# A change to a kernel

A Trainium2 kernel in raw Bass. Each change is traced through the code before it is run; then its result is given, and at the end why.

## The inputs

The reference program's inputs, by name, type and shape:

~~~text
x: float32 [4, 512, 512]
ctx_512: float32 [4, 512, 128]
mask_SxS2_bk1: bool [512, 512]
mask_BxS2_bf0: bool [4, 512]
L0_xattn_Wq: float32 [128, 128]
L0_xattn_bq: float32 [128]
L0_xattn_Wk: float32 [128, 128]
L0_xattn_bk: float32 [128]
L0_ffn_router_w: float32 [512, 8]
L0_ffn_gate_up_w: float32 [8, 512, 512]
L0_ffn_down_w: float32 [8, 256, 512]
L0_ffn_shared_gate_w: float32 [512, 256]
L0_ffn_shared_up_w: float32 [512, 256]
L0_ffn_shared_down_w: float32 [256, 512]
~~~

## The kernel

This version passes the check below. Parts that the changes do not touch are left out, as marked.

~~~python
import numpy as np
import concourse.bass as bass
from concourse import mybir
from contextlib import ExitStack
P = 128
B, S, D, H = 4, 512, 512, 128
T = B * S
TILES = T // P
RT = S // P
KC = D // P
E, K, I = 8, 2, 256
IC = I // P
SHARED = 0
CH = 2
ROUTED = (K * T + E * (P - 1)) // P
JOBS = TILES + ROUTED
EPS = 1e-5
SCALING = float(H) ** -0.5
# ... lines 19 to 21 left out
XS = 4
X2S = 6
TS = 3
LAG = 2
AHEAD = 2
ROW = D + E
CHUNKS = 3 * (E + 1)
EARLY = 3 * (E - 1)
NC = K * TILES
CAREFUL = 8
READY = EARLY + 1
LAST = CHUNKS - 3
FIRST = TILES - LAG
# ... lines 35 to 41 stand in the diff
    xn_dram = nc.dram_tensor("xn_rows", (T, ROW), f32, kind="Internal").ap()
    xn_t = xn_dram.rearrange("(t p) d -> t p d", p=P)
    stack = ExitStack()
    with stack:
        def sem(name):
            return stack.enter_context(nc.semaphore(name))
# ... lines 48 to 54 stand in the diff
            offset = top_of[0]
            top_of[0] = (offset + int(np.prod(shape[1:])) * size[dt] + 31) // 32 * 32
            assert top_of[0] <= nc.sbuf_usable_end
            return at(offset, name, shape, dt)
        def here():
            return top_of[0]
        gu_hi_at = here()
        gu_hi = new("gu_hi", [P, E + 1, KC, 2 * I], f32r)
        dn_hi_at = here()
        dn_hi = new("dn_hi", [P, E + 1, IC, D], f32r)
        gu_lo_at = here()
        gu_lo = new("gu_lo", [P, E + 1, KC, 2 * I], bf16)
        dn_lo_at = here()
        dn_lo = new("dn_lo", [P, E + 1, IC, D], bf16)
        ctx_in = at(gu_hi_at + 6 * 8192, "ctx_in", [P, TILES, H])
        qkT = at(gu_hi_at + 7 * 8192, "qkT", [P, 2 * T])
        ctxT = at(dn_hi_at + 6 * 4096, "ctxT", [P, 2, S])
        mask_pen = at(dn_hi_at + 7 * 4096, "mask_pen", [P, RT, S], bf16)
        kpad_pen = at(dn_hi_at + 8 * 4096, "kpad_pen", [P, B, S], bf16)
        mask_in = at(gu_lo_at + 6 * 4096, "mask_in", [P, RT, S], u8)
        kpad_in = at(gu_lo_at + 6 * 4096 + 2048, "kpad_in", [P, B, S], u8)
        xn = at(gu_lo_at + 7 * 4096, "xn", [P, XS, D])
        wqk = at(dn_lo_at + 6 * 2048, "wqk", [P, 2, H])
        wqkT = at(dn_lo_at + 6 * 2048 + 1024, "wqkT", [P, 2, H])
        pen = at(dn_lo_at + 7 * 2048, "pen", [P, XS, S], bf16)
        x_hi_at = here()
        x_hi = new("x_hi", [P, TS, KC, P], f32r)
        x_lo_at = here()
# ... lines 83 to 85 left out
        h = new("h", [P, 2, I])
        h_hi = new("h_hi", [P, 2, IC, P], f32r)
        h_lo = new("h_lo", [P, 2, IC, P], f32r)
        h_bf = new("h_bf", [P, 2, IC, P], bf16)
        stage = new("stage", [P, 3, CH, D])
        x2_at = here()
        x2 = new("x2", [P, X2S, D])
        xin_at = here()
        xin = new("xin", [P, XS, D])
        new("xg_end", [P, XS * E])
        y = at(x2_at, "y", [P, XS, D])
        xg = at(xin_at, "xg", [P, XS, ROW])
        arena = [x2_at + XS * D * 4]
        def old(name, shape, dt=f32):
            offset = arena[0]
            arena[0] = (offset + int(np.prod(shape[1:])) * size[dt] + 31) // 32 * 32
            assert arena[0] <= xin_at + XS * D * 4
            return at(offset, name, shape, dt)
        oh = old("oh", [P, K, TILES * E])
        eq_at = arena[0]
        eq = old("eq", [P, TILES, E])
        lgs = old("lgs", [P, TILES, E])
# ... lines 108 to 132 stand in the diff
        jgather = new("jgather", [P, ROUTED], i32)
        jscatter = new("jscatter", [P, ROUTED], i32)
        jneed = new("jneed", [P, XS - 1, ROUTED], i32)
        efl = new("efl", [P, ROUTED])
        ohs = at(x_bf_at + 1024, "ohs", [P, (TILES + 2) * E], bf16)
        p8 = at(x_bf_at + 1024 + 288, "p8", [P, TILES, E])
        top = new("top", [P, K, TILES])
        best = new("best", [P, TILES])
        pexp = new("pexp", [P, TILES, E])
# ... lines 142 to 151 stand in the diff
        rw_lo = new("rw_lo", [P, KC, E], bf16)
        bqk = new("bqk", [P, 2])
        mhalf = new("mhalf", [P, 2])
        bn = new("bn", [P, XS, 2, 6])
        mv = new("mv", [P, XS, 2, 2])
# ... lines 157 to 163 left out
        rinv = new("rinv", [P, XS])
        spent = new("spent", [P, 1])
        zeros = at(x2_at + (X2S - 1) * D * 4, "zeros", [P, D])
        qT = qkT[:, 0:T]
        kT = qkT[:, T:2 * T]
# ... lines 169 to 185 stand in the diff
        ld_w, ld_b, ld_ctx0, ld_ctx, ld_mask, ld_rw = (
            sem("ld_w"), sem("ld_b"), sem("ld_ctx0"), sem("ld_ctx"), sem("ld_mask"), sem("ld_rw"))
        ld_x, ld_st, st_xn, st_y = sems("ld_x"), sems("ld_st", 3), sems("st_xn"), sems("st_y", X2S)
        gt_xg, add_y = sems("gt_xg"), sems("add_y")
        st_trash, st_p8 = sem("st_trash"), sem("st_p8")
        c_ident, c_half, c_table, zero_s = sem("c_ident"), sem("c_half"), sem("c_table"), sem("zero_s")
        hi_s, lo_s, lolast_s, rwhi_s, rwlo_s = sem("hi_s"), sem("lo_s"), sem("lolast_s"), sem("rwhi_s"), sem("rwlo_s")
        bq_ready, wT_ps, wT_ready, ctxT_ps, ctxT_ready, proj_ps, proj_ready = (
            sem("bq_ready"), sem("wT_ps"), sem("wT_ready"), sem("ctxT_ps"), sem("ctxT_ready"), sem("proj_ps"),
            sem("proj_ready"))
        pen_ready, pen_s = sem("pen_ready"), sem("pen_s")
        score_ps, raw_s, max_s, nbias_s, exp_s, rinv_s, x2_s = (
            sem("score_ps"), sem("raw_s"), sem("max_s"), sem("nbias_s"), sem("exp_s"), sem("rinv_s"), sem("x2_s"))
        bn1_s, bn2_s, mv1_s, mv2_s, ve_s, rstd_s, nrstd_s, nmr_s, xn_s = (
            sem("bn1_s"), sem("bn2_s"), sem("mv1_s"), sem("mv2_s"), sem("ve_s"), sem("rstd_s"), sem("nrstd_s"), sem("nmr_s"), sem("xn_s"))
        xT_ps, xhi_s, xbf_s, xlo_s, logit_ps = (
            sem("xT_ps"), sem("xhi_s"), sem("xbf_s"), sem("xlo_s"), sem("logit_ps"))
# ... lines 203 to 211 stand in the diff
        dn_src = down_w.rearrange("e (k p) d -> e p k d", p=P)
        def third(pair, c):
            place, i = c // 3, c % 3
            return pair[0][:, place, CH * i:CH * (i + 1), :] if i < 2 else pair[1][:, place]
        def chunks(s):
# ... lines 217 to 222 left out
        def _(sp):
# ... lines 224 to 231 left out
            for i in range(2):
                for half, w in enumerate((sg_w, su_w)):
                    sp.dma_start(stage[:, i, :, half * I:(half + 1) * I],
# ... lines 235 to 238 left out
            def weights(c):
                expert, i = c // 3 - 1, c % 3
                sp.wait_ge(lo_s, c - 2)
                src = gu_src[expert, :, CH * i:CH * (i + 1), :] if i < 2 else dn_src[expert]
                sp.dma_start(stage[:, i], src).then_inc(ld_st[i], 16)
# ... lines 244 to 246 left out
            def xn_store(t):
                sp.wait_ge(xn_s, t + 1)
                sp.dma_start(xn_t[t][:, 0:D], xn[:, t % XS, :]).then_inc(st_xn[t % XS], 16)
# ... lines 250 to 263 left out
            sp.wait_ge(p8_s, 2)
            sp.dma_start(xn_dram.rearrange("(t p) d -> p t d", p=P)[:, :, D:ROW], p8[:]).then_inc(st_p8, 16)
# ... lines 266 to 270 left out
        def _(pool):
            steps = [0]
            def then(ins):
                steps[0] += 1
                ins.then_inc(pool_step, 1)
                pool.wait_ge(pool_step, steps[0])
            g = nc.gpsimd
            def iota(dst, pattern, base_, mult):
                return g.iota(dst, pattern=pattern, base=base_, channel_multiplier=mult,
                              allow_small_or_imprecise_dtypes=True)
            then(g.memset(ident[:], 0.0))
            g.affine_select(out=ident[:], in_=ident[:], compare_op=ALU.not_equal, fill=1.0, base=0,
                            pattern=[[-1, P]], channel_multiplier=1).then_inc(c_ident, 1)
            g.memset(mhalf[:], -0.5).then_inc(c_half, 1)
            pool.wait_ge(c_half, 1)
            def inv_std(r, first, end, number):
                g.tensor_scalar(ve[:, r, first:end], mv[:, r, first:end, 1], EPS, None, ALU.add).then_inc(ve_s, 1)
                pool.wait_ge(ve_s, number)
                g.tensor_tensor(rstd[:, r, first:end], ve[:, r, first:end], mhalf[:, first:end], ALU.pow).then_inc(rstd_s, 1)
            def negated_std(t):
                r = (t - AHEAD) % XS
                g.tensor_scalar(nrstd[:, r:r + 1], rstd[:, r, 1:2], -1.0, None, ALU.mult).then_inc(nrstd_s, 1)
# ... lines 293 to 295 left out
            def pair_inv_std(s):
# ... lines 297 to 301 left out
                if s < TILES - 1:
                    g.tensor_scalar(nmr[:, s % XS:s % XS + 1], mv[:, s % XS, 0, 0:1], rstd[:, s % XS, 0:1], -1.0,
                                    ALU.mult, ALU.mult).then_inc(nmr_s, 1)
                if BIAS <= s + AHEAD < TILES:
                    negated_std(s + AHEAD)
            def penalty(t):
                if t >= XS:
                    pool.wait_ge(max_s, t - XS + 1)
                g.tensor_tensor(pen[:, t % XS, :], mask_pen[:, t % RT, :], kpad_pen[:, t // RT, :],
                                ALU.add).then_inc(pen_s, 1)
            def low_part(c):
                pool.wait_ge(hi_s, c + 1)
                g.tensor_tensor(third((gu_lo, dn_lo), c), stage[:, c % 3], third((gu_hi, dn_hi), c).bitcast(f32),
                                ALU.subtract).then_inc(lo_s, 1)
# ... lines 316 to 322 left out
            g.dma_start(out_t[TILES:TILES + XS].rearrange("r p d -> p r d"),
                        zeros[:].unsqueeze(1).to_broadcast([P, XS, D])).then_inc(st_trash, 16)
# ... lines 325 to 332 left out
            for s in range(TILES):
# ... lines 334 to 341 left out
                    low_part(c)
                if s == 4:
                    iota(idx8[:], [[-1, E]], E, 0)
                    iota(k128[:], [[P, TILES]], 0, 0)
                    iota(iotap[:], [[1, P]], 0, 0)
# ... lines 347 to 358 stand in the diff
                    g.affine_select(out=triangle[:], in_=triangle[:], compare_op=ALU.is_gt, fill=0.0, base=0,
                                    pattern=[[1, P]], channel_multiplier=-1).then_inc(c_table, 1)
            pool.wait_ge(pexp_s, TILES)
            g.tensor_scalar(p8[:], pexp[:], BIG, 1.0, ALU.min, ALU.add).then_inc(p8_s, 1)
            def gather(n):
                r = n % XS
                if n < TILES + XS:
                    pool.wait_ge(table_s, 1)
                else:
                    pool.wait_ge(h_s, n - XS + 1)
                g.indirect_dma_start(
                    out=xg[:, r, :], out_offset=None, in_=xn_dram,
                    in_offset=bass.IndirectOffsetOnAxis(ap=jgather[:, n - TILES:n - TILES + 1], axis=0),
                    bounds_check=T - 1).then_inc(gt_xg[r], 16)
            def needed(n, d):
                return pool.value_load(jneed[0:1, d - 1, n - TILES:n - TILES + 1], min_val=16,
                                       max_val=16 * (ROUTED // XS + 1))
            def scatter(n):
                r, turn = n % XS, (n - TILES) // XS
                first = n < TILES + 2 * XS - 1
                need = [] if first else [needed(n, d) for d in range(1, XS)]
                pool.wait_ge(y_s, n + 1)
                for d in range(1, XS):
                    if not first:
                        pool.wait_ge(add_y[(n - d) % XS], need[d - 1])
                    elif n - d >= TILES:
                        pool.wait_ge(add_y[(n - d) % XS], 16 * ((n - d - TILES) // XS + 1))
                g.indirect_dma_start(
                    out=out, out_offset=bass.IndirectOffsetOnAxis(ap=jscatter[:, n - TILES:n - TILES + 1], axis=0),
                    in_=y[:, r, :], in_offset=None, bounds_check=T + XS * P - 1, compute_op=ALU.add).then_inc(add_y[r], 16)
# ... lines 389 to 398 left out
            pool.wait_ge(scatter_s, 1)
            pool.wait_ge(need_s, XS - 1)
# ... lines 401 to 407 left out
        def _(act):
# ... lines 409 to 415 left out
            def ctx_copy(b):
# ... lines 417 to 419 left out
                a.copy(ctxT[:, b % 2, :], ps_ctxT[:]).then_inc(ctxT_ready, 1)
            def projections(b):
                for w, dst in enumerate((qT, kT)):
# ... lines 423 to 425 left out
            def expo(s):
                if s >= BIAS:
                    act.wait_ge(nrstd_s, s + 1 - BIAS)
                    act.wait_ge(max_s, s + 1)
                    a.mul(nbias[:, s % XS:s % XS + 1], rowmax[:, s % XS:s % XS + 1],
# ... lines 431 to 434 left out
            def high_part(c):
                act.wait_ge(ld_st[c % 3], 16 * (c // 3 + (2 if c % 3 < 2 else 1)))
                a.copy(third((gu_hi, dn_hi), c), stage[:, c % 3]).then_inc(hi_s, 1)
            def half_tanh(n):
# ... lines 439 to 441 left out
                a.activation(h[:, n % 2, :], ps_g(n)[:, 0:I], ACT.Tanh, scale=0.5).then_inc(act_s, 1)
            def x_high(n):
                act.wait_ge(xT_ps, n + 1)
                if n >= TS:
                    act.wait_ge(g_ps, n - TS + 1)
                    act.wait_ge(logit_ps, min(n - TS + 1, TILES))
                a.copy(x_hi[:, n % TS], rows_T(n)).then_inc(xhi_s, 1)
                a.copy(x_bf[:, n % TS], rows_T(n)).then_inc(xbf_s, 1)
            def h_high(n):
# ... lines 451 to 457 stand in the diff
                act.wait_ge(logit_ps, t + 1)
                a.activation(pexp[:, t, :], ps_logit[:, E * t:E * (t + 1)], ACT.Exp, scale=-1.0).then_inc(pexp_s, 1)
            def normal(s):
                act.wait_ge(nmr_s, s + 1)
# ... lines 462 to 467 left out
            a.copy(wqkT[:].rearrange("p w o -> p (w o)"), ps_wT[:, 0:2 * H]).then_inc(wT_ready, 1)
            ctx_copy(0)
            act.wait_ge(ld_b, 32)
            a.mul(bqk[:, 0:1], bqk[:, 0:1], SCALING).then_inc(bq_ready, 1)
# ... lines 472 to 475 left out
            a.copy(rw_hi[:], rw[:]).then_inc(rwhi_s, 1)
# ... lines 477 to 503 left out
            chosen_exp(FIRST - 1)
            h_high(FIRST - 1)
            x_high(TILES - 1)
            chosen_exp(TILES - 2)
            late_high(EARLY + 1)
            late_high(EARLY + 2)
            act.wait_ge(lgs_s, 2)
            chosen_exp(TILES - 1)
            half_tanh(TILES - 2)
# ... lines 513 to 527 stand in the diff
                act.wait_ge(hT_ps, n - 1)
                a.activation(h[:, n % 2, :], ps_g(n)[:, 0:I], ACT.Silu,
                             scale=xg[:, n % XS, bass.ds(e + (D - 1), 1)]).then_inc(act_s, 1)
            h_high(TILES - 2)
            h_high(TILES - 1)
            x_high(TILES)
            act.wait_ge(expert_s, 1)
# ... lines 535 to 544 left out
        def _(dve):
# ... lines 546 to 560 left out
            def raw_scores(t):
                dve.wait_ge(score_ps, t + 1)
                dve.wait_ge(mv1_s, t + 1)
                v.scalar_tensor_tensor(ps_score[t % 2][:], xin[:, t % XS, :], mv[:, (t - AHEAD) % XS, 1, 0:1],
                                       ps_score[t % 2][:], ALU.subtract, ALU.mult).then_inc(raw_s, 1)
            def mask_and_max(t):
                dve.wait_ge(raw_s, t + 1)
                dve.wait_ge(pen_s, t + 1)
                v.tensor_tensor_reduce(out=ps_score[t % 2][:], in0=ps_score[t % 2][:], in1=pen[:, t % XS, :], scale=1.0,
                                       scalar=MASKED / 2, op0=ALU.add, op1=ALU.max,
                                       accum_out=rowmax[:, t % XS:t % XS + 1]).then_inc(max_s, 1)
            def neg_max(t):
                dve.wait_ge(max_s, t + 1)
                dve.wait_ge(rstd_s, t + 1)
                v.tensor_scalar(nbias[:, t % XS:t % XS + 1], rowmax[:, t % XS:t % XS + 1],
                                rstd[:, (t - AHEAD) % XS, 1:2], -1.0, ALU.mult, ALU.mult).then_inc(nbias_s, 1)
# ... lines 577 to 579 left out
            def residual(t):
# ... lines 581 to 583 left out
                elif t == X2S - 1:
                    dve.wait_ge(st_trash, 16)
                v.scalar_tensor_tensor(x2[:, t % X2S, :], ps_score[t % 2][:], rinv[:, t % XS:t % XS + 1],
                                       xin[:, t % XS, :], ALU.mult, ALU.add).then_inc(x2_s, 1)
            def x_low(n):
                dve.wait_ge(xbf_s, n + 1)
                if n >= TS:
                    dve.wait_ge(g_ps, n - TS + 1)
                    dve.wait_ge(logit_ps, min(n - TS + 1, TILES))
                v.tensor_tensor(x_lo[:, n % TS], rows_T(n), x_hi[:, n % TS].bitcast(f32), ALU.subtract).then_inc(xlo_s, 1)
            def h_low(n):
# ... lines 595 to 601 stand in the diff
                v.scalar_tensor_tensor(h[:, n % 2, :], h[:, n % 2, :], 1.0, ps_g(n)[:, 0:I], ALU.add,
                                       ALU.mult).then_inc(sm_s, 1)
                dve.wait_ge(sm_s, n + 1)
                v.scalar_tensor_tensor(h[:, n % 2, :], ps_g(n)[:, I:2 * I], 0.5, h[:, n % 2, :], ALU.mult,
                                       ALU.mult).then_inc(h_s, 1)
            def y_shared(n):
                dve.wait_ge(y_ps, n + 1)
                dve.wait_ge(xn_s, n + 1)
                v.tensor_tensor(x2[:, n % X2S, :], ps_y(n)[:], x2[:, n % X2S, :], ALU.add).then_inc(y_s, 1)
            dve.wait_ge(ld_mask, 32)
            v.tensor_scalar(mask_pen[:], mask_in[:], MASKED, None, ALU.mult).then_inc(pen_ready, 1)
            x_stats(0)
            x_mean(0)
            v.tensor_scalar(kpad_pen[:], kpad_in[:], MASKED, None, ALU.mult).then_inc(pen_ready, 1)
# ... lines 616 to 618 left out
            v.tensor_tensor(rw_lo[:], rw[:], rw_hi[:].bitcast(f32), ALU.subtract).then_inc(rwlo_s, 1)
            for s in range(TILES):
# ... lines 621 to 625 left out
                if j >= 0:
                    x_low(j)
                if s + AHEAD < TILES:
                    x_stats(s + AHEAD)
                if j >= 1:
                    h_low(j - 1)
# ... lines 632 to 640 left out
                if s < TILES - 1:
                    x2_stats(s)
                    if j >= 1:
                        y_shared(j - 1)
                    x2_mean(s)
            steps = [0]
            def then(ins):
                steps[0] += 1
                ins.then_inc(dve_step, 1)
                dve.wait_ge(dve_step, steps[0])
            def wide(column, shape):
                return column.unsqueeze(2).to_broadcast(shape)
            def fetch(part, first, end):
                dve.wait_ge(logit_ps, end)
                if part == 0:
                    dve.wait_ge(pexp_s, end)
                    dve.wait_ge(st_y[(TILES - X2S) % X2S], stored_y(TILES - X2S))
                else:
                    dve.wait_ge(pexp_s, end - 1)
                    dve.wait_ge(st_y[(TILES - X2S + 1) % X2S], stored_y(TILES - X2S + 1))
                v.tensor_copy(lgs[:, first:end, :].rearrange("p t e -> p (t e)"), ps_logit[:, E * first:E * end]).then_inc(lgs_s, 1)
                dve.wait_ge(lgs_s, part + 1)
            def choose(k, first, end):
                n = end - first
                src = lgs[:, first:end, :]
                ids = idx8[:].unsqueeze(1).to_broadcast([P, n, E])
                chosen = oh[:, k].rearrange("p (t e) -> p t e", e=E)[:, first:end, :]
                then(v.tensor_reduce(top[:, k, first:end], src, X, ALU.max))
                then(v.tensor_tensor(eq[:, first:end, :], src, wide(top[:, k, first:end], [P, n, E]), ALU.is_equal))
                then(v.tensor_tensor(eq[:, first:end, :], eq[:, first:end, :], ids, ALU.mult))
                then(v.tensor_reduce(best[:, first:end], eq[:, first:end, :], X, ALU.max))
# ... lines 672 to 682 stand in the diff
                dve.wait_ge(st_xn[t % XS], stored_xn(t - XS))
                dve.wait_ge(xT_ps, t - XS + 1)
                v.tensor_scalar(xn[:, t % XS, :], x2[:, t % X2S, :], mv[:, t % XS, 0, 0:1], rstd[:, t % XS, 0:1],
                                ALU.subtract, ALU.mult).then_inc(xn_s, 1)
            def weights_of_choices():
                dve.wait_ge(p8_s, 1)
                v.reciprocal(p8[:], p8[:]).then_inc(p8_s, 1)
# ... lines 690 to 702 stand in the diff
                    then(v.tensor_reduce(slot[:], both2[:].rearrange("p k (t e) -> p (k t) e", e=E), X, ALU.add))
                v.tensor_scalar(job[:], slot[:], 7, None, ALU.logical_shift_right)
                then(v.tensor_scalar(row[:], slot[:], P - 1, None, ALU.bitwise_and))
                then(v.tensor_copy(jobf[:], job[:]))
                v.tensor_copy(rowf[:], row[:]).then_inc(row_s, 1)
# ... lines 708 to 725 stand in the diff
            def scatter_waits():
                for d in range(1, XS):
# ... lines 728 to 740 stand in the diff
                    dve.wait_ge(st_xn[t % XS], stored_xn(t))
                    dve.wait_ge(xT_ps, t + 1)
                else:
                    dve.wait_ge(max_s, TILES)
# ... lines 745 to 779 stand in the diff
                e = dve.value_load(jexpert[0:1, n - TILES:n - TILES + 1], min_val=1, max_val=E)
                dve.wait_ge(act_s, n + 1)
                v.scalar_tensor_tensor(h[:, n % 2, :], ps_g(n)[:, I:2 * I], xg[:, n % XS, bass.ds(e + (D - 1), 1)],
                                       h[:, n % 2, :], ALU.mult, ALU.mult).then_inc(h_s, 1)
            def y_routed(n):
# ... lines 785 to 790 left out
            x_low(TILES)
            for n in range(TILES, JOBS):
                if n > TILES:
                    h_low(n - 1)
# ... lines 795 to 797 left out
                if n + 1 < JOBS:
                    x_low(n + 1)
                if n > TILES:
                    y_routed(n - 1)
            h_low(JOBS - 1)
            y_routed(JOBS - 1)
        @block.tensor
        def _(pe):
            tn = nc.tensor
            def ctx_transpose(b):
# ... lines 808 to 810 left out
                for r in range(RT):
                    last = tn.transpose(ps_ctxT[:, r * P:(r + 1) * P], ctx_in[:, b * RT + r, :], ident[:])
                last.then_inc(ctxT_ps, 1)
            def projections(b):
# ... lines 815 to 817 left out
                for w in range(2):
                    if b:
                        pe.wait_ge(proj_ready, 2 * b - 1 + w)
                    tn.matmul(ps_proj[w][:], wqkT[:, w, :], ctxT[:, b % 2, :], start=True, stop=True).then_inc(proj_ps, 1)
# ... lines 822 to 827 left out
            def xn_transpose(t):
                pe.wait_ge(xn_s, t + 1)
                if t:
                    pe.wait_ge(xbf_s, t)
                    pe.wait_ge(xlo_s, t)
                for k in range(KC):
                    last = tn.transpose(ps_xT[0][:, k * P:(k + 1) * P], xn[:, t % XS, k * P:(k + 1) * P], ident[:])
                last.then_inc(xT_ps, 1)
            def logits(t):
                if t == 0:
                    pe.wait_ge(rwlo_s, 1)
                else:
                    pe.wait_ge(pexp_s, t)
# ... lines 841 to 847 left out
                for k in range(KC):
                    last = tn.matmul(dst, x_hi[:, t % TS, k, :], rw_hi[:, k, :], start=False, stop=(k == KC - 1))
                last.then_inc(logit_ps, 1)
# ... lines 851 to 864 left out
            def logit_product(t, i):
                dst = ps_logit[:, E * t:E * (t + 1)]
                x_part = x_hi if i < KC else x_lo
                last = tn.matmul(dst, x_part[:, t % TS, i % KC, :], rw_hi[:, i % KC, :], start=(i == 0),
                                 stop=(i == 2 * KC - 1))
                if i < KC:
                    tn.matmul(dst, x_bf[:, t % TS, i, :], rw_lo[:, i, :], start=False, stop=False)
                if i == 2 * KC - 1:
                    last.then_inc(logit_ps, 1)
            def gate_up_low_and_logits(n, e):
                pe.wait_ge(pexp_s, n)
                pe.wait_ge(xbf_s, n + 1)
                for k in range(KC):
                    logit_product(n, k)
                    tn.matmul(ps_g(n)[:], x_bf[:, n % TS, k, :], gu_lo[:, e, k, :], start=False, stop=False)
            def down_and_logits(n, e, t):
# ... lines 881 to 883 left out
                for c in range(IC):
                    tn.matmul(ps_y(n)[:], h_hi[:, n % 2, c, :], dn_hi[:, e, c, :], start=(c == 0), stop=False)
                pe.wait_ge(hbf_s, n + 1)
                for c in range(IC):
                    logit_product(t, KC + c)
                    tn.matmul(ps_y(n)[:], h_bf[:, n % 2, c, :], dn_lo[:, e, c, :], start=False, stop=False)
                pe.wait_ge(hlo_s, n + 1)
                for c in range(IC):
                    last = tn.matmul(ps_y(n)[:], h_lo[:, n % 2, c, :], dn_hi[:, e, c, :], start=False, stop=(c == IC - 1))
                last.then_inc(y_ps, 1)
                for k in range(IC, KC):
                    logit_product(t, KC + k)
            def gate_up_rest(n, e):
                pe.wait_ge(xlo_s, n + 1)
                for k in range(KC):
                    last = tn.matmul(ps_g(n)[:], x_lo[:, n % TS, k, :], gu_hi[:, e, k, :], start=False, stop=(k == KC - 1))
# ... lines 900 to 910 stand in the diff
                if n == FIRST - 1:
                    pe.wait_ge(x2_s, TILES)
                elif n >= FIRST:
                    pe.wait_ge(y_s, n - 1)
                elif n:
                    pe.wait_ge(y_s, n)
                for c in range(IC):
                    tn.matmul(ps_y(n)[:], h_hi[:, n % 2, c, :], dn_hi[:, e, c, :], start=(c == 0), stop=False)
                pe.wait_ge(hbf_s, n + 1)
                for c in range(IC):
                    tn.matmul(ps_y(n)[:], h_bf[:, n % 2, c, :], dn_lo[:, e, c, :], start=False, stop=False)
                pe.wait_ge(hlo_s, n + 1)
                for c in range(IC):
# ... lines 924 to 930 stand in the diff
                    tn.matmul(ps_rank[:, d * E:], ones[:], ohs[:, E:(TILES + 2 - d) * E], start=False, stop=False)
                last = tn.matmul(ps_rank, triangle[:], ohs[:, E:], start=False, stop=True)
                last.then_inc(rank_ps, 1)
            def job_rows(part):
# ... lines 935 to 942 stand in the diff
                    tn.transpose(bank[2][:, 0:P], ident[:], ident[:])
            pe.wait_ge(c_ident, 1)
            pe.wait_ge(ld_w, 32)
            for w in range(2):
                last = tn.transpose(ps_wT[:, w * H:(w + 1) * H], wqk[:, w, :], ident[:])
            last.then_inc(wT_ps, 1)
# ... lines 949 to 952 left out
            for s in range(TILES):
# ... lines 954 to 960 left out
                if j >= 0:
                    gate_up_high(j, SHARED)
                    if 1 <= j < FIRST - 1:
                        gate_up_low_and_logits(j, SHARED)
                    else:
                        gate_up_low(j, SHARED)
                if s + 1 < TILES:
                    scores(s + 1)
                if j >= 0:
                    gate_up_rest(j, SHARED)
                if s >= 1:
                    xn_transpose(s - 1)
                if 1 <= j < FIRST - 1:
                    down_and_logits(j - 1, SHARED, j)
                elif j >= 1:
                    down(j - 1, SHARED)
                if 0 <= j < FIRST - 1:
                    h_transpose(j)
                if j == 0:
# ... lines 980 to 1008 stand in the diff
                if n > TILES + 1:
                    pe.wait_ge(xbf_s, n - 1)
                    pe.wait_ge(xlo_s, n - 1)
                elif n == TILES:
                    pe.wait_ge(xbf_s, TILES)
                    pe.wait_ge(xlo_s, TILES)
                for k in range(KC):
                    last = tn.transpose(ps_xT[n % 2][:, k * P:(k + 1) * P], xg[:, n % XS, k * P:(k + 1) * P], ident[:])
                last.then_inc(xT_ps, 1)
            pe.wait_ge(expert_s, 1)
            x_transpose(TILES)
            before = None
            for n in range(TILES, JOBS):
# ... lines 1022 to 1029 left out
                if n > TILES:
                    h_transpose(n - 1)
# ... lines 1032 to 1035 left out
                if n > TILES:
                    down(n - 1, before)
                before = e
            h_transpose(JOBS - 1)
# ... lines 1040 to 1056 left out
~~~

## The check

Each version is built for the chip and then run in the instruction-level simulator with its race detector on. The run must end, and the outputs must be finite and agree with the reference within bounds. A version can fail by a data race, a semaphore race, a deadlock, NaN or inf, wrong values, a read of memory that it has not written, or a refusal by the build. The simulator fills memory that was never written with NaN and refuses most reads of bytes that still belong to an earlier tile. The race detector takes semaphore waits and drains, with what follows from them, as order. Queue order serves between TensorE's matmuls and transposes, except in the row-tile case below; on another engine it does not order a compute instruction's write after an earlier compute instruction's read, whatever the distance. It also counts as data races, when nothing orders them, two engines on one PSUM bank and 32-partition quadrant, reads included; two matmuls from different row tiles of one tiling mode into one bank and quadrant; and two Pool instructions in which different Q7 cores both read or both write the same 16 partitions, the cores being counted from each operand's start partition. A wait on an engine's compute instruction covers its earlier compute instructions. Most reads of SBUF or PSUM bytes last written under another tensor's name are refused, padding included.

## Change 1, to the kernel above

~~~diff
--- before.py
+++ after.py
@@ -35,7 +35,7 @@
 BIAS = 7
 def build(nc, x, ctx, mask, kpad, wq, bq, wk, bk, router_w, gate_up_w, down_w, sg_w, su_w, sd_w, out):
     f32r = mybir.dt.float32r
-    f32, bf16, i32, u8 = mybir.dt.float32, mybir.dt.bfloat16, mybir.dt.int32, mybir.dt.uint8
+    f32, bf16, f16, i32, u8 = mybir.dt.float32, mybir.dt.bfloat16, mybir.dt.float16, mybir.dt.int32, mybir.dt.uint8
     ALU, ACT, X = mybir.AluOpType, mybir.ActivationFunctionType, mybir.AxisListType.X
     x_t = x.rearrange("b (r p) d -> (b r) p d", p=P)
     out_t = out.rearrange("(t p) d -> t p d", p=P)
@@ -48,7 +48,7 @@
         def sems(name, n=XS):
             return [sem(f"{name}{i}") for i in range(n)]
         top_of = [(nc.sbuf_base + 31) // 32 * 32]
-        size = {f32: 4, f32r: 4, bf16: 2, i32: 4, u8: 1}
+        size = {f32: 4, f32r: 4, bf16: 2, f16: 2, i32: 4, u8: 1}
         def at(offset, name, shape, dt=f32):
             return nc.alloc_sbuf_tensor_at(name, shape, dt, offset=offset, align_bytes=32)
         def new(name, shape, dt=f32):
@@ -108,25 +108,24 @@
         both = at(eq_at, "both", [P, K, TILES * E])
         both2_at = arena[0]
         both2 = old("both2", [P, K, TILES * E])
-        amap = at(both2_at, "amap", [P, 2, ROUTED])
-        tok = at(both2_at + 320, "tok", [P, ROUTED])
-        hole = at(both2_at + 480, "hole", [P, ROUTED])
+        hole = at(both2_at, "hole", [P, ROUTED])
+        as_large = at(both2_at, "as_large", [P, 2, E, E])
         place = old("place", [P, TILES, E])
         other = at(arena[0], "other", [P, XS - 1, ROUTED])
+        larger = at(arena[0], "larger", [P, 2, E, E])
         cmp = old("cmp", [P, E, TILES])
         ecmp = old("ecmp", [P, ROUTED, E], bf16)
-        G = old("G", [P, NC, ROUTED], bf16)
-        R = old("R", [P, NC, 2, ROUTED], bf16)
-        OB = [at(x_hi_at + 2048, "OB0", [P, NC // 4, P], bf16), at(x_lo_at + 2048, "OB1", [P, NC // 4, P], bf16)]
+        G = old("G", [P, NC, ROUTED], f16)
+        rowf = old("rowf", [P, NC])
+        OB = at(gu_hi_at + 8 * 8192, "OB", [P, NC, P], f16)
         ident = new("ident", [P, P])
         ones = new("ones", [P, P], bf16)
         triangle = new("triangle", [P, P], bf16)
-        iotap = new("iotap", [P, P], bf16)
+        iotap = new("iotap", [P, P], f16)
         idx8 = new("idx8", [P, E])
         k128 = new("k128", [P, TILES])
         jcol = new("jcol", [P, ROUTED])
         jlow = new("jlow", [P, CAREFUL], i32)
-        tok1 = new("tok1", [P, 1])
         pidx = new("pidx", [P, ROUTED + 1])
         turns16 = new("turns16", [P, ROUTED + 1])
         jexpert = new("jexpert", [P, ROUTED], i32)
@@ -142,10 +141,12 @@
         slot = new("slot", [P, NC], i32)
         job = new("job", [P, NC], i32)
         row = new("row", [P, NC], i32)
-        rowf = new("rowf", [P, NC], bf16)
-        jobf = new("jobf", [P, NC], bf16)
-        jcolb = new("jcolb", [P, ROUTED], bf16)
-        ntile = [new(f"ntile{i}", [P, 4 + E]) for i in range(4)]
+        jobf = new("jobf", [P, NC], f16)
+        tokens = new("tokens", [P, NC])
+        below = new("below", [P, E, E])
+        jcolb = new("jcolb", [P, ROUTED], f16)
+        ntile = new("ntile", [P, 4 + E])
+        ends = new("ends", [P, E])
         base = new("base", [P, E])
         rw = new("rw", [P, KC, E])
         rw_hi = new("rw_hi", [P, KC, E], f32r)
@@ -169,17 +170,18 @@
         bank = [stack.enter_context(nc.psum_tensor(f"bank{i}", [P, 512], f32)) for i in range(8)]
         ps_score = bank[0:2]
         ps_xT = bank[2:4]
-        ps_hT = bank[5]
         ps_wT = bank[3]
         ps_ctxT = bank[4]
         ps_proj = bank[5:7]
         ps_logit = bank[7][:, 0:TILES * E]
         ps_rank = bank[7][:, TILES * E:(2 * TILES + 1) * E]
-        ps_map = bank[7][:, (2 * TILES + 1) * E:(2 * TILES + 1) * E + 2 * ROUTED]
+        ps_map = bank[7][:, (2 * TILES + 1) * E:(2 * TILES + 1) * E + ROUTED]
         def ps_g(n):
             return bank[0] if n >= TILES - 1 and n % 2 else bank[4]
         def ps_y(n):
             return bank[1] if n >= FIRST - 1 and n % 2 else bank[6]
+        def ps_hT(n):
+            return bank[7] if n == TILES - 1 else bank[5]
         def rows_T(n):
             src = ps_xT[n % 2 if n >= TILES else 0]
             return src[:].rearrange("p (k t) -> p k t", k=KC)
@@ -203,9 +205,9 @@
         g_ps, act_s, sm_s, h_s, hT_ps, hhi_s, hbf_s, hlo_s, y_ps, y_s = (
             sem("g_ps"), sem("act_s"), sem("sm_s"), sem("h_s"), sem("hT_ps"), sem("hhi_s"), sem("hbf_s"), sem("hlo_s"),
             sem("y_ps"), sem("y_s"))
-        lgs_s, pexp_s, p8_s, ohs_s, rank_ps, G_s, R0_s, R1_s, OB_s, map_ps, map_s, expert_s, row_s, table_s, scatter_s, need_s = (
-            sem("lgs_s"), sem("pexp_s"), sem("p8_s"), sem("ohs_s"), sem("rank_ps"), sem("G_s"), sem("R0_s"), sem("R1_s"),
-            sem("OB_s"), sem("map_ps"), sem("map_s"), sem("expert_s"), sem("row_s"), sem("table_s"), sem("scatter_s"), sem("need_s"))
+        lgs_s, pexp_s, p8_s, oh_s, ohs_s, rank_ps, G_s, OB_s, map_ps, expert_s, row_s, table_s, scatter_s, need_s = (
+            sem("lgs_s"), sem("pexp_s"), sem("p8_s"), sem("oh_s"), sem("ohs_s"), sem("rank_ps"), sem("G_s"),
+            sem("OB_s"), sem("map_ps"), sem("expert_s"), sem("row_s"), sem("table_s"), sem("scatter_s"), sem("need_s"))
         pool_step, dve_step = sem("pool_step"), sem("dve_step")
         block = stack.enter_context(nc.Block())
         gu_src = gate_up_w.rearrange("e (k p) f -> e p k f", p=P)
@@ -347,12 +349,14 @@
                 if s == 5:
                     iota(jcol[:], [[1, ROUTED]], 0, 0)
                     iota(jcolb[:], [[1, ROUTED]], 0, 0)
-                    iota(tok1[:], [[0, 1]], 1, 1)
+                    iota(tokens[:], [[0, K], [P, TILES]], 1, 1)
                 if s == 6:
                     iota(turns16[:], [[16, (ROUTED + 1) // XS], [0, XS]], 0, 0)
                     iota(pidx[:], [[0, (ROUTED + 1) // XS], [P, XS]], T + 1, 1)
-                    for i in range(4):
-                        g.memset(ntile[i][:], 0.0)
+                    g.memset(ntile[:], 0.0)
+                    then(g.memset(below[:], 1.0))
+                    g.affine_select(out=below[:], in_=below[:], compare_op=ALU.is_gt, fill=0.0, base=0,
+                                    pattern=[[1, E], [-1, E]], channel_multiplier=0)
                 if s == 7:
                     g.memset(ones[:], 1.0)
                     then(g.memset(triangle[:], 1.0))
@@ -451,7 +455,7 @@
                 act.wait_ge(hT_ps, n + 1)
                 if n >= 2:
                     act.wait_ge(y_ps, n - 1)
-                bank_ = ps_hT[:, 0:I].rearrange("p (c t) -> p c t", c=IC)
+                bank_ = ps_hT(n)[:, 0:I].rearrange("p (c t) -> p c t", c=IC)
                 a.copy(h_hi[:, n % 2], bank_).then_inc(hhi_s, 1)
                 a.copy(h_bf[:, n % 2], bank_).then_inc(hbf_s, 1)
             def chosen_exp(t):
@@ -513,15 +517,8 @@
             half_tanh(TILES - 1)
             act.wait_ge(c_half, 1)
             a.activation(spent[:], mhalf[:, 0:1], ACT.Silu)
-            act.wait_ge(G_s, 1)
-            for t in range(TILES):
-                last = a.mul(R[:].rearrange("p (k t) m j -> p k t m j", k=K)[:, :, t, 1, :],
-                             G[:].rearrange("p (k t) j -> p k t j", k=K)[:, :, t, :], float(P * t))
-                if t % (TILES // 2) == TILES // 2 - 1:
-                    last.then_inc(R0_s, 1)
+            act.wait_ge(map_ps, 4)
             late_high(EARLY + 3)
-            act.wait_ge(map_ps, 4)
-            a.copy(amap[:].rearrange("p a j -> p (a j)"), ps_map).then_inc(map_s, 1)
             def silu(n):
                 e = act.value_load(jexpert[0:1, n - TILES:n - TILES + 1], min_val=1, max_val=E)
                 act.wait_ge(g_ps, n + 1)
@@ -595,7 +592,7 @@
                 dve.wait_ge(hbf_s, n + 1)
                 if n >= 2:
                     dve.wait_ge(y_ps, n - 1)
-                v.tensor_tensor(h_lo[:, n % 2], ps_hT[:, 0:I].rearrange("p (c t) -> p c t", c=IC),
+                v.tensor_tensor(h_lo[:, n % 2], ps_hT(n)[:, 0:I].rearrange("p (c t) -> p c t", c=IC),
                                 h_hi[:, n % 2].bitcast(f32), ALU.subtract).then_inc(hlo_s, 1)
             def gated_shared(n):
                 dve.wait_ge(act_s, n + 1)
@@ -672,11 +669,29 @@
                 then(v.tensor_tensor(chosen, ids, wide(best[:, first:end], [P, n, E]), ALU.is_equal))
                 if k == 0:
                     then(v.scalar_tensor_tensor(src, chosen, -BIG, src, ALU.mult, ALU.add))
-            def chosen_sum():
+            def sum_of_choices(first, end):
+                v.tensor_tensor(ohs[:, (first + 1) * E:(end + 1) * E], oh[:, 0, first * E:end * E], oh[:, 1, first * E:end * E],
+                                ALU.add).then_inc(ohs_s, 1)
+            def clear_ends():
                 dve.wait_ge(g_ps, FIRST)
+                dve.wait_ge(logit_ps, FIRST)
                 v.memset(ohs[:, 0:E], 0.0)
                 v.memset(ohs[:, (TILES + 1) * E:], 0.0)
-                v.tensor_tensor(ohs[:, E:(TILES + 1) * E], oh[:, 0], oh[:, 1], ALU.add).then_inc(ohs_s, 1)
+            def choose_both(first, end):
+                n = end - first
+                src = lgs[:, first:end, :]
+                seen = src.unsqueeze(2).to_broadcast([P, n, E, E])
+                own = src.unsqueeze(3).to_broadcast([P, n, E, E])
+                v.tensor_tensor(larger[:], seen, own, ALU.is_gt)
+                then(v.tensor_tensor(as_large[:], seen, own, ALU.is_ge))
+                then(v.tensor_tensor(as_large[:], as_large[:], below[:].unsqueeze(1).to_broadcast([P, n, E, E]), ALU.mult))
+                then(v.tensor_tensor(larger[:], larger[:], as_large[:], ALU.max))
+                then(v.tensor_reduce(eq[:, first:end, :], larger[:], X, ALU.add))
+                v.tensor_scalar(ohs[:, (first + 1) * E:(end + 1) * E].rearrange("p (t e) -> p t e", e=E),
+                                eq[:, first:end, :], float(K), None, ALU.is_lt).then_inc(ohs_s, 1)
+                for k in range(K):
+                    v.tensor_scalar(oh[:, k].rearrange("p (t e) -> p t e", e=E)[:, first:end, :], eq[:, first:end, :],
+                                    float(k), None, ALU.is_equal).then_inc(oh_s, 1)
             def last_normal():
                 t = TILES - 1
                 dve.wait_ge(rstd_s, t + AHEAD + 1)
@@ -690,13 +705,12 @@
             def count():
                 dve.wait_ge(rank_ps, 1)
                 then(v.tensor_tensor(cmp[:], wide(ps_rank[:, TILES * E:], [P, E, TILES]), k128[:].unsqueeze(1).to_broadcast([P, E, TILES]), ALU.is_gt))
-                then(v.tensor_reduce(ntile[0][:, 4:], cmp[:], X, ALU.add))
-                for i, d in enumerate((1, 2, 4)):
-                    then(v.tensor_tensor(ntile[i + 1][:, 4:], ntile[i][:, 4:], ntile[i][:, 4 - d:4 - d + E], ALU.add))
-                then(v.tensor_tensor(base[:], ntile[3][:, 4:], ntile[0][:, 4:], ALU.subtract))
+                then(v.tensor_reduce(ntile[:, 4:], cmp[:], X, ALU.add))
+                then(v.tensor_tensor_scan(base[:], ones[:, 0:E], ntile[:, 3:3 + E], 0.0, ALU.mult, ALU.add))
                 then(v.scalar_tensor_tensor(place[:], base[:].unsqueeze(1).to_broadcast([P, TILES, E]), float(P),
                                             ps_rank[:, 0:TILES * E].rearrange("p (t e) -> p t e", e=E), ALU.mult, ALU.add))
             def place_of_choice():
+                dve.wait_ge(oh_s, K)
                 then(v.tensor_tensor(both2[:], oh[:], place[:].rearrange("p t e -> p (t e)").unsqueeze(1).to_broadcast(
                     [P, K, TILES * E]), ALU.mult))
                 with nc.allow_low_precision("whole numbers"):
@@ -708,18 +722,15 @@
             def job_of_choice():
                 v.tensor_tensor(G[:], wide(jobf[:], [P, NC, ROUTED]), jcolb[:].unsqueeze(1).to_broadcast([P, NC, ROUTED]),
                                 ALU.is_equal).then_inc(G_s, 1)
-                dve.wait_ge(G_s, 1)
-                v.tensor_scalar(R[:, :, 0, :], G[:], tok1[:], None, ALU.mult).then_inc(R1_s, 1)
             def row_of_choice(part):
-                n = NC // 4
-                if part >= 2:
-                    dve.wait_ge(map_ps, part - 1)
                 dve.wait_ge(row_s, 1)
-                v.tensor_tensor(OB[part % 2][:], iotap[:].unsqueeze(1).to_broadcast([P, n, P]),
-                                wide(rowf[:, part * n:(part + 1) * n], [P, n, P]), ALU.is_equal).then_inc(OB_s, 1)
+                for i in range(part * NC // 4, (part + 1) * NC // 4):
+                    last = v.tensor_scalar(OB[:, i, :], iotap[:], rowf[:, i:i + 1], tokens[:, i:i + 1], ALU.is_equal, ALU.mult)
+                last.then_inc(OB_s, 1)
             def job_experts():
+                then(v.tensor_tensor(ends[:], base[:], ntile[:, 4:], ALU.add))
                 then(v.tensor_tensor(ecmp[:], wide(jcol[:], [P, ROUTED, E]),
-                                     ntile[3][:, 4:].unsqueeze(1).to_broadcast([P, ROUTED, E]), ALU.is_ge))
+                                     ends[:].unsqueeze(1).to_broadcast([P, ROUTED, E]), ALU.is_ge))
                 then(v.tensor_reduce(efl[:], ecmp[:], X, ALU.add))
                 then(v.tensor_scalar(jexpert[:], efl[:], float(E - 1), 1.0, ALU.min, ALU.add))
                 v.tensor_scalar(jlow[:], jexpert[:, 0:CAREFUL], 3.0, 3.0, ALU.mult, ALU.add).then_inc(expert_s, 1)
@@ -728,13 +739,13 @@
                     then(v.tensor_tensor(other[:, d - 1, d:], efl[:, d:], efl[:, 0:ROUTED - d], ALU.not_equal))
                     v.scalar_tensor_tensor(jneed[:, d - 1, d:], other[:, d - 1, d:], 16.0, turns16[:, 0:ROUTED - d],
                                            ALU.mult, ALU.add).then_inc(need_s, 1)
-            def tables():
-                dve.wait_ge(map_s, 1)
-                then(v.tensor_tensor(tok[:], amap[:, 0], amap[:, 1], ALU.add))
-                v.tensor_scalar(jgather[:], tok[:], -1.0, 0.0, ALU.add, ALU.max).then_inc(table_s, 1)
-                then(v.tensor_scalar(hole[:], tok[:], 0.0, None, ALU.is_equal))
+            def rows_to_gather():
+                dve.wait_ge(map_ps, 4)
+                v.tensor_scalar(jgather[:], ps_map, -1.0, 0.0, ALU.add, ALU.max).then_inc(table_s, 1)
+            def rows_to_scatter():
+                then(v.tensor_scalar(hole[:], ps_map, 0.0, None, ALU.is_equal))
                 then(v.tensor_tensor(hole[:], hole[:], pidx[:, 0:ROUTED], ALU.mult))
-                v.scalar_tensor_tensor(jscatter[:], tok[:], -1.0, hole[:], ALU.add, ALU.add).then_inc(scatter_s, 1)
+                v.scalar_tensor_tensor(jscatter[:], ps_map, -1.0, hole[:], ALU.add, ALU.add).then_inc(scatter_s, 1)
             def last_low(c):
                 if c % 3 < 2:
                     t = TILES - 2 + c % 3
@@ -745,35 +756,34 @@
                 dve.wait_ge(hi_s, c + 1)
                 v.tensor_tensor(third((gu_lo, dn_lo), c), stage[:, c % 3], third((gu_hi, dn_hi), c).bitcast(f32),
                                 ALU.subtract).then_inc(lolast_s, 1)
+            last_normal()
+            x_low(TILES - 2)
             fetch(0, 0, FIRST)
-            x_low(TILES - 2)
-            last_normal()
             choose(0, 0, FIRST)
-            h_low(FIRST - 1)
             x_low(TILES - 1)
             choose(1, 0, FIRST)
+            clear_ends()
+            sum_of_choices(0, FIRST)
             fetch(1, FIRST, TILES)
-            choose(0, FIRST, TILES)
-            choose(1, FIRST, TILES)
-            chosen_sum()
+            choose_both(FIRST, TILES)
             weights_of_choices()
             count()
             place_of_choice()
             job_of_choice()
-            row_of_choice(0)
-            row_of_choice(1)
-            row_of_choice(2)
-            row_of_choice(3)
-            job_experts()
-            tables()
+            for part in range(4):
+                row_of_choice(part)
+            rows_to_gather()
+            h_low(FIRST - 1)
             gated_shared(TILES - 2)
+            rows_to_scatter()
             gated_shared(TILES - 1)
             y_shared(FIRST - 2)
+            job_experts()
             h_low(TILES - 2)
+            y_shared(FIRST - 1)
+            h_low(TILES - 1)
             scatter_waits()
-            y_shared(FIRST - 1)
             last_low(LAST)
-            h_low(TILES - 1)
             y_shared(TILES - 2)
             y_shared(TILES - 1)
             def gated(n):
@@ -900,11 +910,14 @@
                 last.then_inc(g_ps, 1)
             def h_transpose(n):
                 pe.wait_ge(h_s, n + 1)
-                if n:
+                if n == TILES:
+                    pe.wait_ge(hlo_s, n - 1)
+                    pe.wait_ge(hbf_s, n - 1)
+                elif n and n != TILES - 1:
                     pe.wait_ge(hlo_s, n)
                     pe.wait_ge(hbf_s, n)
                 for c in range(IC):
-                    last = tn.transpose(ps_hT[:, c * P:(c + 1) * P], h[:, n % 2, c * P:(c + 1) * P], ident[:])
+                    last = tn.transpose(ps_hT(n)[:, c * P:(c + 1) * P], h[:, n % 2, c * P:(c + 1) * P], ident[:])
                 last.then_inc(hT_ps, 1)
             def down(n, e):
                 pe.wait_ge(hhi_s, n + 1)
@@ -924,7 +937,7 @@
                     last = tn.matmul(ps_y(n)[:], h_lo[:, n % 2, c, :], dn_hi[:, e, c, :], start=False, stop=(c == IC - 1))
                 last.then_inc(y_ps, 1)
             def ranks():
-                pe.wait_ge(ohs_s, 1)
+                pe.wait_ge(ohs_s, 2)
                 pe.wait_ge(c_table, 1)
                 tn.matmul(ps_rank, ones[:], ohs[:, 0:(TILES + 1) * E], start=True, stop=False)
                 for d in range(2, TILES + 1):
@@ -935,8 +948,7 @@
                 n = NC // 4
                 pe.wait_ge(OB_s, part + 1)
                 for i in range(part * n, (part + 1) * n):
-                    last = tn.matmul(ps_map, OB[part % 2][:, i - part * n, :], R[:, i].rearrange("p m j -> p (m j)"),
-                                     start=(i == 0), stop=(i == NC - 1))
+                    last = tn.matmul(ps_map, OB[:, i, :], G[:, i], start=(i == 0), stop=(i == NC - 1))
                 last.then_inc(map_ps, 1)
             def keep_busy(count):
                 for _ in range(count):
@@ -980,29 +992,28 @@
                     logits(j)
             logits(FIRST - 1)
             h_transpose(FIRST - 1)
+            xn_transpose(TILES - 1)
             gate_up_high(TILES - 2, SHARED)
-            xn_transpose(TILES - 1)
             pe.wait_ge(lgs_s, 1)
             logits(TILES - 2)
             gate_up_low(TILES - 2, SHARED)
             logits(TILES - 1)
             gate_up_rest(TILES - 2, SHARED)
             gate_up_high(TILES - 1, SHARED)
-            down(FIRST - 1, SHARED)
             pe.wait_ge(pexp_s, TILES)
             ranks()
             gate_up_low(TILES - 1, SHARED)
             gate_up_rest(TILES - 1, SHARED)
-            keep_busy(28)
-            pe.wait_ge(R1_s, 1)
+            keep_busy(20)
+            pe.wait_ge(G_s, 1)
             for part in range(4):
-                pe.wait_ge(R0_s, min(part + 1, 2))
                 job_rows(part)
-                keep_busy(4)
-            keep_busy(6)
+                keep_busy(5)
+            down(FIRST - 1, SHARED)
             h_transpose(TILES - 2)
+            pe.wait_ge(scatter_s, 1)
+            h_transpose(TILES - 1)
             down(TILES - 2, SHARED)
-            h_transpose(TILES - 1)
             down(TILES - 1, SHARED)
             def x_transpose(n):
                 pe.wait_ge(gt_xg[n % XS], 16 * ((n - TILES) // XS + 1))
~~~

### Trace

1. Hunks in order.
- f16 is added, with size 2.
- Arena: amap, tok and R go; hole, as_large, larger, G in f16 and rowf are placed there. OB moves to `gu_hi_at + 8 * 8192`.
- iotap, jobf and jcolb become f16; tokens, below, one ntile and ends are new.
- ps_map shrinks to ROUTED columns; ps_hT(15) is bank 7, the others bank 5.
- Semaphores: oh_s in; R0_s, R1_s and map_s out.
- Pool: tokens iota; below memset and select.
- ACT: the R products and the amap copy go; `act.wait_ge(map_ps, 4)` precedes late_high(24).
- DVE: sum_of_choices, clear_ends, choose_both, a scan in count, the new row_of_choice, rows_to_gather and rows_to_scatter, and a new call order with job_experts after them.
- PE: ranks waits ohs_s 2; h_transpose waits change; job_rows, down(13) and the order of h_transpose(15) and down(14) change.

2. Constants: TILES = 16, FIRST = 14, NC = 32, ROUTED = (4096 + 1016) // 128 = 39, EARLY = 21, LAST = 24.

3. choose_both, n = 2. seen[t,i,j] = src[t,j] and own = src[t,i]. below keeps 1 where i - j > 0, so a tie goes to the lower index, as idx8 = 8 - e did. The rank lands in eq, `is_lt` 2 gives ohs, and `is_equal` k gives oh[k]. The larger write has no wait of its own, but the next `then` covers it. Free dims are 2, 8, 8, three per operand. Is below written in time? Pool writes it at s = 6; last_normal's `dve.wait_ge(rstd_s, t + AHEAD + 1)` asks for 18, the reciprocal deviation of tile 15's own x2, later on Pool. Closed.

4. ohs. It lies at x_bf_at + 1024, slot 1, whose reader is tile 13. clear_ends waits g_ps 14 and logit_ps 14, after gate_up_low(13) and logits(13). Writes are ohs[0:8], [8:120], [120:136], [136:144], all 144 columns. ohs_s reaches 2 from one engine, and PE waits 2. The DVE reads of logits precede that, and `pe.wait_ge(pexp_s, TILES)` covers ACT. ranks may therefore use start=True in bank 7.

5. count. ntile[:, 3] is 0 from the memset, so the scan with ones over [0, n0..n6] gives the exclusive prefix. ends = base + ntile gives the former inclusive one. place_of_choice waits oh_s 2. Closed.

6. OB takes 32*128*2 = 8192 bytes, place 8 of gu_hi. kT lies there (qkT is 16384 bytes from place 7); its score matmuls finish before the final choices. Chunk 24 is written by late_high(24), after map_ps 4. Token + 1 reaches 2048, exact in f16 (11 significant bits). The two pointer scalars rowf and tokens are both f32, and the Trainium skill's VectorE page requires only that two such scalars in one instruction have the same dtype. Values are sound.

7. Does bank 7 collide? rows_to_gather waits map_ps 4. rows_to_scatter reads ps_map until its last instruction increments scatter_s; PE waits scatter_s 1 before h_transpose(15). Meanwhile PE touches bank 2 (keep_busy), bank 1 (down(13)) and bank 5 (h_transpose(14)). ACT's last bank 7 read before that is covered by pexp_s 16. Closed. For n = 16, h_transpose waits hlo_s 15 and hbf_s 15, so tile 14's readers of bank 5 are finished. For n = 17 the count is again 17.

8. Is there a cycle?
- PE job_rows needs OB_s 1..4, given before DVE waits map_ps 4.
- DVE h_low(13) gives hlo_s 14; down(13) runs and gives y_ps 14.
- gated_shared(14) gives h_s 15, then rows_to_scatter gives scatter_s, then gated_shared(15) gives h_s 16, so h_transpose(15) runs.
- y_shared(12) makes y_s 13 for down(14); y_shared(13) makes 14 for down(15); h_low(15) needs y_ps 14, already given.
No cycle shows in the printed lines.

9. Arena bytes, from x2_at. oh 8192..9216; eq ..9728; lgs ..10240; both2 ..11264; place ..11776; cmp ..12288. x2 is 6*2048 = 12288 bytes, so xin_at = x2_at + 12288, exactly where ecmp begins. ecmp is 39*8*2 = 624 bytes, xin_at + 0..624. G is 32*39*2 = 2496 bytes, xin_at + 640..3136; rowf ends at 3264. as_large and hole lie in both2; larger (512) and other (468) fit in 11776..12288. These are x2 slot 5, free after fetch(1)'s st_y wait.

10. What else lives at xin_at? `xg = at(xin_at, "xg", [P, XS, ROW])`, 2080 bytes a slot. gather(16) writes xg[:, 0], xin_at + 0..2080, which contains all of ecmp. Its printed wait is `pool.wait_ge(table_s, 1)`. Before the change, job_experts() stood ahead of tables(), so table_s covered ecmp's write and its reduce read. G and rowf remain safe: G's matmul reads end by map_ps 4 and rowf's DVE reads by OB_s, both ahead of table_s.

11. After the change, DVE runs rows_to_gather (table_s becomes 1), h_low(13), gated_shared(14), rows_to_scatter, gated_shared(15), y_shared(12), and only then job_experts, with `then(v.tensor_tensor(ecmp[:], ...is_ge))` and `then(v.tensor_reduce(efl[:], ecmp[:], ...))`. Pool is released at table_s and may start gather(16) at once. Does anything make job_experts wait for gather(16)? Its only waits are on dve_step, and the DVE calls before it need h, y and map semaphores, none derived from gt_xg[0]. Does anything make gather(16) wait for job_experts? `expert_s`, the `dve_step` count that the reduce of ecmp raises, or something later could; gather's printed text has none of them. Lines 389 to 398, around the first gather calls, are left out. The printed `pool.wait_ge(scatter_s, 1)` after them would not help, as scatter_s also precedes job_experts.

12. The consequence: the DMA write of xg[:, 0] and DVE's write and read of ecmp cover the same 624 bytes with no order between them. If the gather lands first, ecmp overwrites the first 156 floats of each gathered row; if it lands between write and read, the expert numbers suffer. The race detector reports the pair in either case.

13. Remaining places. hole and ps_map are read under their own names, and hole is outside xg. jexpert is read by the engines after expert_s. scatter_waits uses other inside x2 slot 5, outside xg and outside y's slots 0..3.

14. Weighing: selection, counting, bank 7 and the semaphore cycle hold. The one fault is ecmp, left inside xg slot 0 while its use moved behind table_s. On the printed waits it is unordered on every schedule; only an unseen wait before the first gather could hide it. The forecast is a data race between gather(16) and job_experts.

Verdict before the run: it fails with a data race (chance of passing: 17 in 100).

### Result

The version failed with a data race.

~~~text
RaceCondition: Single-core race (core 0)
WRITE(ecmp_88) without proper synchronization with prior op WRITE(xg_76) that updates gt_xg0 to 16, but this WRITE only waited on gt_xg0 >= 0. The prior op is SDMA packets on SWDGE queue 0 (qPoolDynamic) engines 0,1,2,3,4,5,6,7,8,9,10,11,12,13,14,15 (#1 on engine 0).
Prior Instruction I-532 :  PL DMACopy out=[dt.float32@xg_76_set:[[2080, 128], [1, 520]]] in=[dt.float32@xn_rows_set:[[520, 2048], [1, 520]], dt.int32@jgather_103_set:[[39, 128], [1, 1]], R[Pool_val_2047_530]] queue=qPoolDynamic mode=Copy oob_is_err=True cce_op=AluOpType.bypass single_packet=False ant_dge_precooked=False  update:S[gt_xg0]+=16
Current Instruction I-3968 : DVE TensorTensor wait:S[dve_step]>=26 out=[dt.bfloat16@ecmp_88_set:[[312, 128], [1, 312]]] in=[dt.float32@jcol_98_set:[[39, 128], [1, 39], [0, 8]], dt.float32@ends_120_set:[[8, 128], [0, 39], [1, 8]]] op=AluOpType.is_ge  update:S[dve_step]++1
~~~

## Trying a fix

Steps 10 to 12 found it: instruction I-532 is the gather writing `xg` slot 0, whose `gt_xg0` update I-3968, the `ecmp` write of `job_experts`, never awaits. Bytes free of `xg` keep the early `table_s`; putting `job_experts` back ahead of `rows_to_gather` would undo the reordering.

~~~diff
--- before.py
+++ after.py
@@ -115,5 +115,5 @@
         larger = at(arena[0], "larger", [P, 2, E, E])
         cmp = old("cmp", [P, E, TILES])
-        ecmp = old("ecmp", [P, ROUTED, E], bf16)
+        ecmp = at(both2_at + 160, "ecmp", [P, ROUTED, E], bf16)
         G = old("G", [P, NC, ROUTED], f16)
         rowf = old("rowf", [P, NC])
~~~

The 624 bytes now occupy both2_at + 160 to + 784, in x2 slot 5, beside hole's 156 bytes and outside every `xg` and `y` slot. The `ends` step's wait covers the earlier DVE uses of `both2` and `as_large`. G and rowf slide down 640 bytes and end at xin_at + 2624, with their reads still ahead of `table_s`. The remaining risk is a second fault in the reordered tail that this race hid, perhaps in left-out lines. Chance of passing: 82 in 100.

The patched version passed the check.

The pass confirms that the reordered tail holds in the simulator once `ecmp` lies outside `xg`; the patched version was not run on a chip. The patch cures the fault: the two uses no longer share bytes, and it adds no wait and keeps the early `table_s`. It gives up no part of the change. G and rowf moved down 640 bytes in the same run, so neither move was tested alone. The printed lines show no other place to mend.

## Why change 1 failed

The rule that decides it, from the DMA page of the Trainium skill, is that a DMA's data has landed only once its full completion count has arrived, so a wait on `dve_step` says nothing of the gather. Before the change, `table_s` came after both uses of `ecmp` and protected the overlap. A chip would be exposed too: `ecmp` can overwrite gathered token values, or the gather can corrupt the expert counts. Actual damage there was not run.

The trace in hindsight. Steps 9 to 11 decided it: the byte sum that puts `ecmp` at xin_at, then the new place of `job_experts()` behind `table_s`. Recounted, 39*8*2 = 624, 520*4 = 2080 and the arena total of 12288 all hold. The result settles the doubt of step 11: the left-out lines around the first gather held no wait that orders it after `job_experts`. Step 3 took the order of the `below` table from Pool's partly unprinted sequence, and step 8 found no cycle in the printed lines only; the patched version, which keeps both, supports them in the simulator.

To carry over. When a call is moved behind the semaphore that releases a DMA, list the tensors it reads or writes and check their byte ranges against that DMA's destination, and those it writes against the DMA's source too, since the old order may have been all that protected an overlap.
